# A change to a kernel

A Trainium2 kernel in raw Bass. Each change is traced through the code before it is run; then its result is given, and at the end why.

## The inputs

From the reference program:

~~~python
kernel_name = 'mk_decoder_postln_d4_seqx_r8_060aa7'
~~~

The reference program's inputs, by name, type and shape:

~~~text
x: float32 [32, 128, 128]
ctx_1024: float32 [32, 77, 128]
mask_SxS2_fk1: float32 [128, 77]
mask_BxSxS2_ik0: int32 [32, 128, 77]
L0_attn_Wq: float32 [128, 128]
L0_attn_Wk: float32 [128, 128]
L0_attn_Wv: float32 [128, 128]
L0_attn_Wo: float32 [128, 128]
L0_xattn_Wq1: float32 [8, 128, 16]
L0_xattn_Wk1: float32 [8, 128, 16]
L0_xattn_Wv1: float32 [8, 128, 16]
L0_xattn_Wo1: float32 [128, 128]
L0_xattn_Wq2: float32 [8, 128, 16]
L0_xattn_Wk2: float32 [8, 128, 16]
L0_xattn_Wv2: float32 [8, 128, 16]
L0_xattn_Wo2: float32 [128, 128]
L0_xattn_E1: float32 [64, 128]
L0_xattn_D1: float32 [128, 64]
L0_xattn_E2: float32 [64, 128]
L0_xattn_D2: float32 [128, 64]
L0_xattn_g1: float32 [128]
L0_xattn_b1: float32 [128]
L0_xattn_g2: float32 [128]
L0_xattn_b2: float32 [128]
L0_xattn_g3: float32 [128]
L0_xattn_b3: float32 [128]
L0_ffn_Wr: float32 [128, 32]
L0_ffn_br: float32 [32]
L0_ffn_Wg_s: float32 [128, 64]
L0_ffn_bg_s: float32 [64]
L0_ffn_Wu_s: float32 [128, 64]
L0_ffn_bu_s: float32 [64]
L0_ffn_Wd_s: float32 [64, 128]
L0_ffn_bd_s: float32 [128]
L0_ffn_Wg: float32 [32, 128, 64]
L0_ffn_bg: float32 [32, 64]
L0_ffn_Wu: float32 [32, 128, 64]
L0_ffn_bu: float32 [32, 64]
L0_ffn_Wd: float32 [32, 64, 128]
L0_ffn_bd: float32 [32, 128]
L1_attn_w_q: float32 [16, 128, 64]
L1_attn_w_k: float32 [16, 128, 64]
L1_attn_w_v: float32 [16, 128, 64]
L1_attn_w_o: float32 [1024, 128]
L1_xattn_Wq: float32 [128, 128]
L1_xattn_bq: float32 [128]
L1_xattn_Wk: float32 [128, 128]
L1_xattn_bk: float32 [128]
L1_xattn_Wv: float32 [128, 128]
L1_xattn_bv: float32 [128]
L1_xattn_Wo: float32 [128, 128]
L1_xattn_bo: float32 [128]
L1_ffn_w1_w: float32 [512, 128]
L1_ffn_w1_s: float32 [512]
L1_ffn_w2_w: float32 [512, 128]
L1_ffn_w2_s: float32 [512]
L1_ffn_h1_w: float32 [512, 512]
L1_ffn_h1_s: float32 [512]
L1_ffn_h2_w: float32 [512, 512]
L1_ffn_h2_s: float32 [512]
L1_ffn_w3_w: float32 [128, 512]
L1_ffn_w3_s: float32 [128]
L2_attn_Wq: float32 [128, 128]
L2_attn_bq: float32 [128]
L2_attn_Wk: float32 [128, 128]
L2_attn_bk: float32 [128]
L2_attn_Wv: float32 [128, 128]
L2_attn_bv: float32 [128]
L2_attn_Wp: float32 [128, 128]
L2_attn_bp: float32 [128]
L2_xattn_Wq: float32 [128, 128]
L2_xattn_bq: float32 [128]
L2_xattn_Wk: float32 [128, 128]
L2_xattn_bk: float32 [128]
L2_xattn_Wv: float32 [128, 128]
L2_xattn_bv: float32 [128]
L2_xattn_Wo: float32 [128, 128]
L2_xattn_bo: float32 [128]
L2_ffn_gate_W: float32 [8, 128]
L2_ffn_w1_e: float32 [8, 128, 512]
L2_ffn_w3_e: float32 [8, 128, 512]
L2_ffn_w2_e: float32 [8, 512, 128]
L2_ffn_w1_s: float32 [8, 128, 64]
L2_ffn_w3_s: float32 [8, 128, 64]
L2_ffn_w2_s: float32 [8, 64, 128]
L3_attn_Wq: float32 [128, 128]
L3_attn_bq: float32 [128]
L3_attn_Wk: float32 [128, 128]
L3_attn_bk: float32 [128]
L3_attn_Wv: float32 [128, 128]
L3_attn_bv: float32 [128]
L3_attn_Wo: float32 [128, 128]
L3_attn_bo: float32 [128]
L3_attn_rel_emb: float32 [511, 8]
L3_xattn_Wq: float32 [128, 128]
L3_xattn_Wk: float32 [128, 128]
L3_xattn_Wv: float32 [128, 128]
L3_xattn_Wo: float32 [128, 128]
L3_ffn_integration_weight: float32 [128]
L3_ffn_mu: float32 [128]
L3_ffn_router_w1: float32 [128, 32]
L3_ffn_router_b1: float32 [32]
L3_ffn_router_w2: float32 [32, 8]
L3_ffn_router_b2: float32 [8]
L3_ffn_halt_w1: float32 [128, 32]
L3_ffn_halt_b1: float32 [32]
L3_ffn_halt_w2: float32 [32, 1]
L3_ffn_halt_b2: float32 [1]
L3_ffn_expert_w1: float32 [8, 256, 64]
L3_ffn_expert_b1: float32 [8, 64]
L3_ffn_expert_w2: float32 [8, 64, 384]
L3_ffn_expert_b2: float32 [8, 384]
L3_ffn_shared_w1: float32 [256, 64]
L3_ffn_shared_b1: float32 [64]
L3_ffn_shared_w2: float32 [64, 384]
L3_ffn_shared_b2: float32 [384]
L3_ffn_shared_weight: float32 []
L3_ffn_refine_w1: float32 [128, 256]
L3_ffn_refine_b1: float32 [256]
L3_ffn_refine_w2: float32 [256, 128]
L3_ffn_refine_b2: float32 [128]
~~~

## The kernel

This version passes the check below. Parts that the changes do not touch are left out, as marked.

~~~python
from contextlib import ExitStack
import numpy as np
import concourse.bass as bass
from concourse import mybir
F32 = mybir.dt.float32
BF16 = mybir.dt.bfloat16
I32 = mybir.dt.int32
U32 = mybir.dt.uint32
ALU = mybir.AluOpType
ACT = mybir.ActivationFunctionType
AX = mybir.AxisListType
ENG = mybir.EngineType
# ... lines 13 to 21 left out
L0A, L0X, L0F, L1A, L1X, L1F, L2A, L2X, L2F, L3A, L3X, L3F = range(12)
LN_KEYS = [L0A, "x1", "x2", "x3", L0X, L0F, L1A, L1X, L1F, L2A, L2X, L2F, L3A, L3X, L3F]
NORMS = ([(L0A, 0), (L0A, 1), ("x1", 0), ("x1", 1), ("x2", 0), ("x3", 0), (L0X, 0), ("x2", 1), ("x3", 1), (L0X, 1)]
         + [(k, g) for k in LN_KEYS[5:] for g in G])
SUBS = [n for n in NORMS if n[0] != L0X]
TURNS = ([(k, g) for k in ("in", L0A, "x1") for g in range(NG)] + [("x2", 0), (L0X, 0), ("x2", 1), (L0X, 1)]
# ... lines 28 to 34 left out
def build(nc, dram, cols, out, steps):
    ctx = ExitStack()
    with ctx:
# ... lines 38 to 51 left out
        y_tok = [sb(f"y_tok{g}", [P, NB, P]) for g in G]
# ... lines 53 to 63 left out
        w_first = [sb(f"w_{L}", [P, cols[L]["_width"]]) for L in (L0A, L0X)]
# ... lines 65 to 68 left out
        def W(L, name, rows=P):
            o, r, c = cols[L][name]
            t = w_first[L] if L in (L0A, L0X) else (w_even if L % 2 == 0 else w_odd)
            return t[0:r, o:o + c]
# ... lines 73 to 94 left out
        res_ready = signal("residual_ready", [("x1", 0), ("x3", 0), ("x1", 1), ("x3", 1), ("x2", 0), ("x2", 1)]
# ... lines 96 to 106 left out
        def pe_turn_state(pe, key, g):
            if key == "in":
                pe.wait_ge(x_loaded.sem, 16 * NG)
            else:
                pe.wait_ge(x_ready.sem, x_ready[key, g])
            for b in range(NB):
                mm = nc.tensor.transpose(ps[:, 6 + g, b * P:(b + 1) * P], src_of(key)[g][:, b, :], ident)
            mm.then_inc(xT_psum.sem, 1)
        def src_of(key):
            return y_tok if key in ("x1", "x2") else x_tok
        def act_copy_state(act, key, g, out, **kw):
            act.wait_ge(xT_psum.sem, xT_psum[key, g])
            nc.scalar.activation(out, bank(6 + g), ACT.Identity, **kw).then_inc(xT_ready.sem, 1)
        def dve_moments(dve, key, g):
            nc.vector.drain()
            for b in range(NB):
                nc.vector.bn_stats(stats[g][:, b, :], y_tok[g][:, b, :])
# ... lines 124 to 127 left out
        def dve_normalise(dve, key, g, out):
            dve.wait_ge(rstd_ready.sem, rstd_ready[key, g])
            for b in range(NB):
                i = nc.vector.tensor_scalar(out[:, b, :], y_tok[g][:, b, :], mean_var[g][:, b, 0:1],
                                            rstd[g][:, b:b + 1], ALU.subtract, ALU.mult)
            i.then_inc(x_ready.sem, 1)
        def dve_sum(dve, key, g, residual=None, twice=False):
            dve.wait_ge(sub_ready.sem, sub_ready[key, g])
            res = x_tok[g] if residual is None else residual
            if key in ("x2", "x3", L1X, L2A, L2X, L3A):
                rk = {"x2": "x1", "x3": "x2"}.get(key, key)
                dve.wait_ge(res_ready.sem, res_ready[rk, g])
            yf = y_tok[g][:, :, :].rearrange("p b d -> p (b d)")
            rf = res[:, :, :].rearrange("p b d -> p (b d)")
            if twice:
                i = nc.vector.scalar_tensor_tensor(out=yf, in0=rf, scalar=2.0, in1=bank(6 + g),
                                                   op0=ALU.mult, op1=ALU.add)
            else:
                i = nc.vector.tensor_tensor(yf, bank(6 + g), rf, ALU.add)
            i.then_inc(sub_read.sem, 1)
            dve_moments(dve, key, g)
        def dve_norm(dve, key, g, residual=None, twice=False):
            dve_sum(dve, key, g, residual, twice)
            dve_normalise(dve, key, g, y_tok[g] if key in ("x1", "x2", "x3") else x_tok[g])
        def pool_rstd(pool, key, g):
            pool.wait_ge(y_ready.sem, y_ready[key, g])
# ... lines 154 to 157 left out
        def pool_add_bias(pool, key, before, g, row):
# ... lines 159 to 183 left out
        def pe_l0a(pe):
# ... lines 185 to 209 left out
            for g in G:
                pe_turn_state(pe, "in", g)
# ... lines 212 to 220 left out
            pe_turn_state(pe, L0A, 0)
# ... lines 222 to 229 left out
        def act_l0a(act):
            def elu_parts(j):
# ... lines 232 to 234 left out
                nc.scalar.activation(a_ex[j % 2], ps[:, 7, 0:2 * P], ACT.Relu, scale=-1.0)
# ... lines 236 to 238 left out
                nc.scalar.activation(a_ex[j % 2], a_ex[j % 2], ACT.Exp, scale=-1.0).then_inc(a_elu.sem, 1)
            for g in G:
                act_copy_state(act, "in", g, xT[g][:, :])
# ... lines 242 to 246 left out
            act_copy_state(act, L0A, 0, xT[0][:, :])
# ... lines 248 to 298 left out
        x_D = [c.take(2 * P) for _ in range(2)]
        x_V = [c.take(P) for _ in range(2)]
        x_max = [c.take(16) for _ in range(2)]
        x_A = c.take(P)
        x_QT = c.take(P)
        x_BT = [c.take(8 * P).rearrange("p (s m) -> p s m", s=8) for _ in range(2)]
        x_M = [c.take(P) for _ in range(2)]
        x_h = [c.take(T) for g in G]
        x_res = [c.take(T).rearrange("p (b d) -> p b d", b=NB) for g in G]
        x_yT = [c.take(T) for g in G]
        x_th = [c.take(T) for g in G]
        X2 = [(n, j) for n in range(2) for j in range(8)]
        x_fold = signal("x_bottlenecks_folded", [0])
        x_M_ready = signal("x_folded_copied", [0])
        x_qkv = signal("x_qkv", X2)
        x_shift = signal("x_shifted", X2)
        x_vs = signal("x_values", X2)
        x_exp = signal("x_exp", X2)
        x_sm = signal("x_softmaxed", X2)
        x_ab = signal("x_kv_and_q", X2)
        x_Am = signal("x_kv_blocks", X2)
        x_qc = signal("x_q_copied", X2)
        x_bt = signal("x_heads", X2)
        x_bm = signal("x_heads_spread", X2)
        x_pr = signal("x_projected", X2)
        x_hp = signal("x_hidden", list(G))
        x_tn = signal("x_tanh", list(G))
        x_hs = signal("x_silu", list(G))
        def x_state(n, g):
            return xT[g] if n == 0 else x_yT[g]
        def pe_l0x(pe):
            nc.tensor.matmul(ps[:, 4, 0:P], W(L0X, "E1", 64), W(L0X, "D1", 64), start=True, stop=True)
            nc.tensor.matmul(ps[:, 4, P:2 * P], W(L0X, "E2", 64), W(L0X, "D2", 64), start=True, stop=True)\
                .then_inc(x_fold.sem, 1)
            def project(n, j):
                g, b = divmod(j, NB)
                if b == 0:
                    if n == 0 and g:
                        pe_turn_state(pe, L0A, g)
                    key = L0A if n == 0 else "x1"
                    if n == 1:
                        pe_turn_state(pe, "x1", g)
                    pe.wait_ge(xT_ready.sem, xT_ready[key, g])
                if (n, j) >= (0, 2):
                    m = 8 * n + j - 2
                    pe.wait_ge(x_shift.sem, m + 1)
                    pe.wait_ge(x_vs.sem, m + 1)
                cs = slice(b * P, (b + 1) * P)
                if n == 0:
                    mm = nc.tensor.matmul(ps[:, j % 2, 0:3 * P], xT[g][:, cs], W(L0X, "qkv0"), start=True, stop=True)
                else:
                    nc.tensor.matmul(ps[:, j % 2, 0:P], x_yT[g][:, cs], W(L0X, "qkv1")[:, 0:P], start=True, stop=True)
                    if j == 0:
                        pe.wait_ge(ctx_loaded.sem, 32)
                    mm = nc.tensor.matmul(ps[0:KC, j % 2, P:3 * P], ctxT[:, j * KC:(j + 1) * KC],
                                          W(L0X, "qkv1")[:, P:3 * P], start=True, stop=True)
                mm.then_inc(x_qkv.sem, 1)
            def kv(n, j):
                pe.wait_ge(x_sm.sem, x_sm[n, j])
                pe.wait_ge(x_vs.sem, x_vs[n, j])
                if (n, j) > (0, 0):
                    pe.wait_ge(x_Am.sem, x_Am[n, j] - 1)
                    pe.wait_ge(x_qc.sem, x_qc[n, j] - 1)
                rows = P if n == 0 else KC
                nc.tensor.matmul(ps[:, 2, 0:P], x_D[j % 2][0:rows, P:2 * P], x_V[j % 2][0:rows, :],
                                 start=True, stop=True)
                nc.tensor.transpose(ps[:, 5, 0:P], x_D[j % 2][:, 0:P], ident).then_inc(x_ab.sem, 1)
            def heads(n, j):
                pe.wait_ge(x_Am.sem, x_Am[n, j])
                pe.wait_ge(x_qc.sem, x_qc[n, j])
                if (n, j) > (0, 0):
                    pe.wait_ge(x_bm.sem, x_bm[n, j] - 1)
                nc.tensor.matmul(ps[:, 3, 0:P], x_A, x_QT, start=True, stop=True).then_inc(x_bt.sem, 1)
            def out(n, j):
                g, b = divmod(j, NB)
                pe.wait_ge(x_bm.sem, x_bm[n, j])
                for s in range(8):
                    mm = nc.tensor.matmul(ps[:, 6 + g, b * P:(b + 1) * P], x_BT[j % 2][:, s, :],
                                          W(L0X, f"Wo{n}")[:, s * P:(s + 1) * P], start=(s == 0), stop=(s == 7))
                mm.then_inc(x_pr.sem, 1)
                if b == NB - 1:
                    nc.tensor.drain().then_inc(sub_ready.sem, 1)
            def hidden(g):
                pe_turn_state(pe, "x2", g)
                pe.wait_ge(xT_ready.sem, xT_ready["x2", g])
                if g == 0:
                    pe.wait_ge(x_M_ready.sem, 1)
                nc.tensor.matmul(bank(4 + g), x_M[0], x_yT[g], start=True, stop=True).then_inc(x_hp.sem, 1)
            def down(g):
                pe.wait_ge(x_hs.sem, x_hs[g])
                for b in range(NB):
                    mm = nc.tensor.matmul(ps[:, 6 + g, b * P:(b + 1) * P], x_h[g][:, b * P:(b + 1) * P], x_M[1],
                                          start=True, stop=True)
                mm.then_inc(sub_ready.sem, 1)
            project(*X2[0])
            for i in range(len(X2) + 2):
                if 0 <= i - 1 < len(X2):
                    heads(*X2[i - 1])
                if i + 1 < len(X2):
                    project(*X2[i + 1])
                if i < len(X2):
                    kv(*X2[i])
                if i >= 2:
# ... lines 402 to 408 stand in the diff
            down(1)
            nc.tensor.drain().then_inc(layer_done.sem, 1)
        def act_l0x(act):
            act.wait_ge(x_fold.sem, 1)
            nc.scalar.activation(x_M[0], ps[:, 4, 0:P], ACT.Copy)
            nc.scalar.activation(x_M[1], ps[:, 4, P:2 * P], ACT.Copy, scale=0.5).then_inc(x_M_ready.sem, 1)
            def ffn_gate(g):
                act_copy_state(act, "x2", g, x_yT[g], scale=W(L0X, "g2c"), bias=W(L0X, "b2c"))
                act.wait_ge(x_hp.sem, x_hp[g])
                nc.scalar.activation(x_th[g], bank(4 + g), ACT.Tanh, scale=0.5).then_inc(x_tn.sem, 1)
            def copy_state(n, g):
                if n == 0:
                    act_copy_state(act, L0A, g, xT[g][:, :])
                else:
                    act_copy_state(act, "x1", g, x_yT[g], scale=W(L0X, "g1c"), bias=W(L0X, "b1c"))
            for i, (n, j) in enumerate(X2):
                if i + 1 < len(X2) and X2[i + 1][1] % NB == 0:
                    copy_state(X2[i + 1][0], X2[i + 1][1] // NB)
                act.wait_ge(x_shift.sem, x_shift[n, j])
                nc.scalar.activation(x_D[j % 2], x_D[j % 2], ACT.Exp, scale=0.5).then_inc(x_exp.sem, 1)
                if i >= 2:
                    act.wait_ge(x_ab.sem, i - 1)
                nc.scalar.activation(x_V[j % 2], ps[:, j % 2, 2 * P:3 * P], ACT.Copy).then_inc(x_vs.sem, 1)
                act.wait_ge(x_ab.sem, x_ab[n, j])
# ... lines 433 to 439 stand in the diff
        def dve_l0x(dve):
            def shift(n, j):
                dve.wait_ge(x_qkv.sem, x_qkv[n, j])
                if (n, j) >= (0, 2):
                    dve.wait_ge(x_ab.sem, x_ab[n, j] - 2)
                d = x_D[j % 2].rearrange("p (h e) -> p h e", e=16)
                s = ps[:, j % 2, 0:2 * P].rearrange("p (h e) -> p h e", e=16)
                m = x_max[j % 2]
                if n == 0:
                    early = C("early").rearrange("p (o e) -> p o e", o=1).to_broadcast([P, 8, 16])
                    nc.vector.tensor_tensor(d[:, 0:8, :], s[:, 0:8, :], early, ALU.add)
                    nc.vector.drain()
                    nc.vector.tensor_reduce(m[:, 0:8], d[:, 0:8, :], AX.X, ALU.max)
                    nc.vector.tensor_reduce(m[:, 8:16], s[:, 8:16, :], AX.X, ALU.max)
                    nc.vector.drain()
                    nc.vector.tensor_tensor(d[:, 0:8, :], d[:, 0:8, :], bcast(m[:, 0:8], 16), ALU.subtract)
                    i = nc.vector.tensor_tensor(d[:, 8:16, :], s[:, 8:16, :], bcast(m[:, 8:16], 16), ALU.subtract)
                else:
                    nc.vector.tensor_reduce(m, s, AX.X, ALU.max)
                    nc.vector.drain()
                    i = nc.vector.tensor_tensor(d, s, bcast(m, 16), ALU.subtract)
                i.then_inc(x_shift.sem, 1)
            def soft(n, j):
                dve.wait_ge(x_exp.sem, x_exp[n, j])
                d = x_D[j % 2].rearrange("p (h e) -> p h e", e=16)
                m = x_max[j % 2]
                nc.vector.tensor_reduce(m, d, AX.X, ALU.add)
                nc.vector.drain()
                nc.vector.reciprocal(m, m)
                nc.vector.drain()
                nc.vector.tensor_tensor(d, d, bcast(m, 16), ALU.mult).then_inc(x_sm.sem, 1)
            def blocks(n, j):
                dve.wait_ge(x_ab.sem, x_ab[n, j])
                if (n, j) > (0, 0):
                    dve.wait_ge(x_bt.sem, x_bt[n, j] - 1)
                nc.vector.tensor_tensor(x_A, ps[:, 2, 0:P], C("block16"), ALU.mult).then_inc(x_Am.sem, 1)
            def spread(n, j):
                dve.wait_ge(x_bt.sem, x_bt[n, j])
                if (n, j) >= (0, 2):
                    dve.wait_ge(x_pr.sem, x_pr[n, j] - 2)
                src = ps[:, 3, 0:P].rearrange("p (o m s) -> p o m s", o=1, s=8).to_broadcast([P, 8, 16, 8])
                msk = C("head16").rearrange("p (h o q) -> p h o q", o=1, q=1).to_broadcast([P, 8, 16, 8])
                dst = x_BT[j % 2].rearrange("p s (h m) -> p h m s", h=8)
                nc.vector.tensor_tensor(dst, src, msk, ALU.mult).then_inc(x_bm.sem, 1)
            def silu(g):
                dve.wait_ge(x_tn.sem, x_tn[g])
                nc.vector.scalar_tensor_tensor(out=x_h[g], in0=x_th[g], scalar=1.0, in1=bank(4 + g),
                                               op0=ALU.add, op1=ALU.mult).then_inc(x_hs.sem, 1)
            def last_sum(g):
                nc.vector.drain()
                nc.vector.tensor_tensor(y_tok[g][:, :, :], y_tok[g][:, :, :], each_sequence(W(L0X, "g3")), ALU.mult)
                nc.vector.drain()
# ... lines 492 to 516 stand in the diff
            dve_sum(dve, "x2", 1, x_res[1])
            dve_normalise(dve, L0X, 0, x_tok[0])
            dve_normalise(dve, "x2", 1, y_tok[1])
            dve_l0f_biased(dve, 0)
            silu(1)
            dve_l0f_weights(dve, 0)
            dve_norm(dve, "x3", 1, x_res[1])
            last_sum(1)
            dve_normalise(dve, L0X, 1, x_tok[1])
        def pool_l0x(pool):
            def affine(key, g, k):
                pool.wait_ge(xT_psum.sem, xT_psum[key, g])
                nc.gpsimd.tensor_tensor(x_res[g], y_tok[g][:, :, :], each_sequence(W(L0X, f"g{k}")), ALU.mult)
                nc.gpsimd.drain()
                nc.gpsimd.tensor_tensor(x_res[g], x_res[g], each_sequence(W(L0X, f"b{k}")), ALU.add)\
                    .then_inc(res_ready.sem, 1)
            for g in G:
                pool_rstd(pool, "x1", g)
                affine("x1", g, 1)
                nc.gpsimd.tensor_tensor(x_tok[g][:, :, :], x_tok[g][:, :, :], each_sequence(W(L0X, "b3")), ALU.add)\
                    .then_inc(res_ready.sem, 1)
            pool_rstd(pool, "x2", 0)
            affine("x2", 0, 2)
            pool_rstd(pool, "x3", 0)
            pool_rstd(pool, L0X, 0)
            pool_rstd(pool, "x2", 1)
            affine("x2", 1, 2)
            pool_rstd(pool, "x3", 1)
            pool_rstd(pool, L0X, 1)
        def split3(src, dst):
            nc.vector.tensor_copy(dst[:, :, 0, :], src)
            nc.vector.drain()
            nc.vector.tensor_tensor(src, src, dst[:, :, 0, :], ALU.subtract)
            nc.vector.drain()
            nc.vector.tensor_copy(dst[:, :, 1, :], src)
            nc.vector.drain()
            nc.vector.tensor_tensor(src, src, dst[:, :, 1, :], ALU.subtract)
            nc.vector.drain()
            return nc.vector.tensor_copy(dst[:, :, 2, :], src)
        def pe_turn_result(pe, key, g, copied, subT):
            pe.wait_ge(copied.sem, copied[g])
            for b in range(NB):
                mm = nc.tensor.transpose(ps[:, 6 + g, b * P:(b + 1) * P], subT[g][:, b * P:(b + 1) * P], ident)
            mm.then_inc(sub_ready.sem, 1)
        c = Carve(0)
        f_lg = [c.take(NB * 32).rearrange("p (b e) -> p b e", b=NB) for g in G]
        f_rep = [c.take(NB * 32).rearrange("p (b e) -> p b e", b=NB) for g in G]
        f_top = [c.take(NB * 8).rearrange("p (b e) -> p b e", b=NB) for g in G]
        f_sum = [c.take(NB) for g in G]
        f_w3 = [c.take(NB * 48).bitcast(BF16).rearrange("p (b s e) -> p b s e", b=NB, s=3) for g in G]
        f_wT3 = [c.take(T // 2, 96).bitcast(BF16) for g in G]
        f_wT = [c.take(T, 32) for g in G]
        f_sg = [c.take(T) for _ in range(2)]
        f_h = [c.take(T) for _ in range(2)]
        f_hw = [c.take(T) for _ in range(2)]
        f_sT = [c.take(T) for g in G]
        f_bdf = c.take(P, 96)
        f_bd3 = c.take(3 * P // 2, 96).bitcast(BF16).rearrange("p (s d) -> p s d", s=3)
        NP = 17
        FP = [(g, p) for g in G for p in range(NP)]
        f_route = signal("f_logits", list(G))
        f_bias = signal("f_logits_biased", list(G))
        f_tanh = signal("f_tanh", list(G))
        f_split = signal("f_weights_split", list(G))
        f_turn = signal("f_weights_turned", list(G))
        f_wc = signal("f_weights_copied", list(G))
        f_gu = signal("f_gate_up", FP)
        f_silu = signal("f_silu", FP)
        f_hid = signal("f_up_done", FP)
        f_wtd = signal("f_hidden_weighted", FP)
        f_down = signal("f_down", FP)
        f_copied = signal("f_result_copied", list(G))
        def pe_l0f_route(pe, g):
            if g == 0:
                pe.wait_ge(w_loaded[L0F].sem, 16)
            pe_turn_state(pe, L0X, g)
            pe.wait_ge(xT_ready.sem, xT_ready[L0X, g])
            for b in range(NB):
                mm = nc.tensor.matmul(ps[:, 4 + g, 32 * b:32 * b + 32], xT[g][:, b * P:(b + 1) * P],
                                      W(L0F, "Wr"), start=True, stop=True)
# ... lines 597 to 651 left out
        def act_affinity(act, g):
            act.wait_ge(f_bias.sem, f_bias[g])
            nc.scalar.activation(f_rep[g], f_lg[g], ACT.Tanh, scale=0.5).then_inc(f_tanh.sem, 1)
        def act_l0f_affinity(act):
            act_copy_state(act, L0X, 0, xT[0][:, :])
            act_affinity(act, 0)
        def act_l0f(act):
# ... lines 659 to 662 left out
            for i, (g, p) in enumerate(FP):
# ... lines 664 to 666 left out
                if i == 5:
                    act_copy_state(act, L0X, 1, xT[1][:, :])
# ... lines 669 to 674 left out
                nc.scalar.activation(f_sg[i % 2][0:rows, :], ps[0:rows, i % 2, :], ACT.Silu, bias=bg)\
# ... lines 676 to 679 left out
        def copy_result(act, g):
            act.wait_ge(f_acc.sem, f_acc[g])
            nc.scalar.activation(f_sT[g], bank(6 + g), ACT.Identity, bias=W(L0F, "bds")).then_inc(f_copied.sem, 1)
# ... lines 683 to 768 left out
        def pe_l1a(pe):
# ... lines 770 to 833 left out
            pe_turn_state(pe, L0F, 0)
# ... lines 835 to 837 left out
            for i in range(NU + 5):
# ... lines 839 to 844 left out
                if i == 5:
                    pe_turn_state(pe, L0F, 1)
# ... lines 847 to 858 left out
        def act_l1a(act):
# ... lines 860 to 873 left out
            act_copy_state(act, L0F, 0, xT[0][:, :])
            values(0)
            project(0)
            for i in range(NU + 5):
# ... lines 878 to 882 left out
                if i < NU:
                    act.wait_ge(b_sub.sem, b_sub[i])
                    nc.scalar.activation(b_P[i % 3], b_P[i % 3], ACT.Exp, scale=0.125).then_inc(b_exp.sem, 1)
                if i == 5:
                    act_copy_state(act, L0F, 1, xT[1][:, :])
# ... lines 888 to 1032 left out
        def act_exp(act, L, u, scale):
            act.wait_ge(c_sub.sem, c_sub[L, u])
            p = CB[L]["P"][u % 3]
            nc.scalar.activation(p, p, ACT.Exp, scale=scale).then_inc(c_exp.sem, 1)
# ... lines 1037 to 1043 left out
        def act_heads(act, L, g):
            act.wait_ge(c_pv.sem, c_pv[L, 8 * g + 7])
            kw = {} if L == L3X else {"bias": W(L, "bv")}
            nc.scalar.activation(CB[L]["oT"][g], bank(6 + g), ACT.Identity, **kw).then_inc(c_oc.sem, 1)
        def dve_less_max(dve, L, u):
# ... lines 1049 to 1056 left out
            if L in (L2X, L3X):
                j = u // 2
                neg = m["neg"][:, j if L == L3X else 0, :].rearrange("p (r k) -> p r k", r=1).to_broadcast([P, 4, KC])
                scale = float(np.float32(8.0) ** np.float32(0.5 if L == L3X else -0.5))
                for o in range(2):
                    nc.vector.scalar_tensor_tensor(out=p4[:, o, :, :], in0=s[:, o, :, :], scalar=scale, in1=neg,
# ... lines 1063 to 1091 left out
        def pe_context(L):
            m = CB[L]
            def run(pe):
# ... lines 1095 to 1103 left out
                def queries(g):
                    pe_turn_state(pe, PREV[L], g)
# ... lines 1106 to 1139 left out
        def act_context(L):
            m = CB[L]
            scale = float(1.0 / np.sqrt(np.float32(8.0))) if L == L1X else 1.0
            def run(act):
                act.wait_ge(c_mask.sem, c_mask[L])
                for g in G:
                    act.wait_ge(c_kvp.sem, c_kvp[L, g])
                    for r in range(4):
                        kw = {} if L == L3X else {"bias": m["bk"][:, r:r + 1]}
                        i = nc.scalar.activation(m["k"][g][:, :, r, :],
                                                 ps[:, g, 0:NB * KC].rearrange("p (b k) -> p b k", b=NB),
                                                 ACT.Identity, scale=C("res4")[:, r:r + 1], **kw)
# ... lines 1152 to 1154 left out
                act_copy_state(act, PREV[L], 0, xT[0][:, :])
                for i in range(16 + 2):
                    if i == 5:
                        act_copy_state(act, PREV[L], 1, xT[1][:, :])
                    if i < 16:
                        act_exp(act, L, i, scale)
# ... lines 1161 to 1231 left out
        def pe_l1f(pe):
            pe.wait_ge(w_loaded[L1F].sem, 16)
            for i, (g, c) in enumerate(GC):
                if c == 0:
                    pe_turn_state(pe, L1X, g)
# ... lines 1237 to 1265 left out
        def act_l1f(act):
            act.wait_ge(g_const.sem, 1)
            for i, (g, c) in enumerate(GC):
                if c == 0:
                    act_copy_state(act, L1X, g, xT[g][:, :])
# ... lines 1271 to 1273 left out
                nc.scalar.activation(g_th[i % 2], bank(i % 2), ACT.Tanh, scale=g_s1h[:, c:c + 1]).then_inc(g_tanh.sem, 1)
            for s, (w, dst) in enumerate((("h1", g_y), ("h2", g_h))):
                for g, c in GC:
                    act.wait_ge(g_mm.sem, g_mm[s, g, c])
                    nc.scalar.activation(dst[g][:, c, :], bank(4 + c % 2), ACT.Gelu, scale=W(L1F, w + "s")[:, c:c + 1])\
                        .then_inc(g_gelu.sem, 1)
            for g in G:
                act.wait_ge(g_acc.sem, g_acc[g])
                nc.scalar.activation(g_sT[g], bank(6 + g), ACT.Identity, scale=W(L1F, "w3s")).then_inc(g_copied.sem, 1)
# ... lines 1283 to 1316 left out
        def pe_l2a(pe):
            pe.wait_ge(w_loaded[L2A].sem, 16)
            for g in G:
                pe_turn_state(pe, L1F, g)
# ... lines 1321 to 1345 left out
        def act_l2a(act):
            for g in G:
                act_copy_state(act, L1F, g, xT[g][:, :])
# ... lines 1349 to 1431 left out
        def pe_l2f(pe):
            pe.wait_ge(w_loaded[L2F].sem, 16)
            def route(g):
                pe_turn_state(pe, L2X, g)
# ... lines 1436 to 1495 left out
        def act_l2f(act):
# ... lines 1497 to 1505 left out
            act_copy_state(act, L2X, 0, xT[0][:, :])
            exps(0)
            weights(0)
            for i, (g, n) in enumerate(EC):
                if i == 9:
                    act_copy_state(act, L2X, 1, xT[1][:, :])
# ... lines 1512 to 1586 left out
        def pe_l3a(pe):
            pe.wait_ge(w_loaded[L3A].sem, 16)
            for g in G:
                pe_turn_state(pe, L2F, g)
# ... lines 1591 to 1644 left out
        def act_l3a(act):
            for g in G:
                act_copy_state(act, L2F, g, xT[g][:, :])
            act.wait_ge(c_mask.sem, c_mask[L3A])
            for g in G:
                act.wait_ge(r_k.sem, r_k[g])
                for r in range(4):
                    i = nc.scalar.activation(R["k"][g][:, :, r, :], bank(4 + g).rearrange("p (b k) -> p b k", b=NB),
                                             ACT.Identity, scale=R["rs"][:, r:r + 1], bias=R["bk"][:, r:r + 1])
# ... lines 1654 to 1781 left out
        def pe_l3f(pe):
# ... lines 1783 to 1866 left out
            for g in G:
                if g == 1:
                    pe.wait_ge(i_taken.sem, i_taken["router", 0])
                pe_turn_state(pe, L3X, g)
# ... lines 1871 to 1904 left out
        def act_l3f(act):
# ... lines 1906 to 1908 left out
            def hidden(s):
                g, it = ST[s]
                for p in range(4):
                    take(("hidden", s, p), i_h[g][p], f=ACT.Gelu, bias=W(L3F, "eb1")[:, p:p + 1])
                take(("hidden", s, 4), i_sh[g][0:64, :], 64, f=ACT.Gelu, bias=W(L3F, "sb1", 64))
                take(("hidden", s, 5), i_hh[g], 32, f=ACT.Gelu, bias=W(L3F, "hb1", 32))
            def halt(s):
                take(("halt", s), i_th[ST[s][0]], f=ACT.Tanh, scale=0.5, bias=i_hb)
            def gates(s, j):
# ... lines 1918 to 1925 left out
                nc.scalar.activation(i_sp[q % 2], i_sp[q % 2], ACT.Exp, scale=-1.0)
                nc.scalar.drain()
                nc.scalar.activation(i_sp[q % 2], i_sp[q % 2], ACT.Ln, bias=1.0).then_inc(i_act.sem, 1)
                act.wait_ge(i_ctl.sem, i_ctl[q, 2])
                nc.scalar.activation(i_tg[q % 2], bank(o + 2), ACT.Tanh, scale=0.5).then_inc(i_act.sem, 1)
                if it:
                    act.wait_ge(i_ctl.sem, i_ctl[q, 0])
                    nc.scalar.activation(i_ta[q % 2], bank(o), ACT.Tanh, scale=0.5).then_inc(i_act.sem, 1)
            def refine(g):
                for k in range(2):
                    take(("refine", g, k), i_h[g][k], f=ACT.Gelu, bias=W(L3F, "fb1")[:, k:k + 1])
                take(("refine", g, 2), i_res[g], f=ACT.Identity, scale=W(L3F, "iw"), bias=i_iwb)
            act.wait_ge(w_loaded[L3F].sem, 16)
            nc.scalar.activation(i_mix[:, 0:1], W(L3F, "sw"), ACT.Tanh, scale=0.5)
            for g in G:
                act_copy_state(act, L3X, g, xT[g][:, :])
                take(("router", g), i_rh[g], 32, f=ACT.Gelu, bias=W(L3F, "rb1", 32))
# ... lines 1943 to 2118 left out
        for L, fs in ((L0X, (pe_l0x, act_l0x, dve_l0x, pool_l0x)), (L0F, (pe_l0f, act_l0f, dve_l0f, pool_l0f)),
# ... lines 2120 to 2128 left out
        with nc.Block() as block:
            @block.sync
            def _(sp):
# ... lines 2132 to 2134 left out
                for L in (L0A, L0X):
# ... lines 2136 to 2146 left out
        with nc.Fori(0, steps) as step:
            with nc.Block() as block:
                @block.sync
                def _(sp):
# ... lines 2151 to 2154 left out
                    if last > L0X:
# ... lines 2156 to 2167 left out
                    for g in G:
                        k = [L0A, L0X, L0F, L1A, L1X, L1F, L2A, L2X, L2F, L3A, L3X, L3F][last - 1]
# ... lines 2170 to 2191 left out
def arrange(inp):
# ... lines 2193 to 2247 left out
    def scale(n):
        return f[n].reshape(-1, P).T
    packs[5] = [("w1", chunks("L1_ffn_w1_w")), ("w2", chunks("L1_ffn_w2_w")), ("h1", chunks("L1_ffn_h1_w")),
                ("h2", chunks("L1_ffn_h2_w")), ("w3", chunks("L1_ffn_w3_w")),
                *[(f"{n}s", scale(f"L1_ffn_{n}_s")) for n in ("w1", "w2", "h1", "h2", "w3")]]
# ... lines 2253 to 2288 left out
    for key, items in packs.items():
# ... lines 2290 to 2296 left out
        cols[key] = where
        arrays["const" if key == "const" else f"w{key}"] = np.ascontiguousarray(np.concatenate(parts, 1))
# ... lines 2299 to 2317 left out
~~~

## The check

Each version is built for the chip and then run in the instruction-level simulator with its race detector on. The run must end, and the outputs must be finite and agree with the reference within bounds. A version can fail by a data race, a semaphore race, a deadlock, NaN or inf, wrong values, a read of memory that it has not written, or a refusal by the build. The simulator fills memory that was never written with NaN and refuses most reads of bytes that still belong to an earlier tile. The race detector takes semaphore waits and drains, with what follows from them, as order. Queue order serves between TensorE's matmuls and transposes, except in the row-tile case below; on another engine it does not order a compute instruction's write after an earlier compute instruction's read, whatever the distance. It also counts as data races, when nothing orders them, two engines on one PSUM bank and 32-partition quadrant, reads included; two matmuls from different row tiles of one tiling mode into one bank and quadrant; and two Pool instructions in which different Q7 cores both read or both write the same 16 partitions, the cores being counted from each operand's start partition. A wait on an engine's compute instruction covers its earlier compute instructions. Most reads of SBUF or PSUM bytes last written under another tensor's name are refused, padding included.

## Change 1, to the kernel above

~~~diff
--- before.py
+++ after.py
@@ -402,7 +402,7 @@
                     out(*X2[i - 2])
                 if i == 14:
                     hidden(0)
-                if i == 15:
+                if i == 16:
                     down(0)
             pe_l0f_route(pe, 0)
             hidden(1)
@@ -433,7 +433,7 @@
                 if i:
                     act.wait_ge(x_bt.sem, i)
                 nc.scalar.activation(x_QT, ps[:, 5, 0:P], ACT.Copy).then_inc(x_qc.sem, 1)
-                if i == 14:
+                if i == 15:
                     ffn_gate(0)
             act_l0f_affinity(act)
             ffn_gate(1)
@@ -492,25 +492,22 @@
                 dve.wait_ge(res_ready.sem, res_ready["x3", g])
                 nc.vector.tensor_tensor(y_tok[g][:, :, :], y_tok[g][:, :, :], x_tok[g][:, :, :], ALU.add)
                 dve_moments(dve, L0X, g)
+            norms = {6: ("x1", 0), 10: ("x1", 1), 14: ("x2", 0)}
             for i in range(len(X2) + 1):
                 if i < len(X2):
                     shift(*X2[i])
-                if i in (6, 10):
-                    dve_normalise(dve, "x1", (i - 6) // 4, y_tok[(i - 6) // 4])
-                if i == 14:
-                    dve_normalise(dve, "x2", 0, y_tok[0])
+                if i in norms:
+                    key, g = norms[i]
+                    dve_sum(dve, key, g, None if key == "x1" else x_res[g])
                 if i:
                     blocks(*X2[i - 1])
                 if i < len(X2):
                     soft(*X2[i])
+                if i in norms:
+                    dve_normalise(dve, *norms[i], y_tok[norms[i][1]])
                 if i:
                     spread(*X2[i - 1])
-                if i in (5, 9):
-                    dve_sum(dve, "x1", (i - 5) // 4)
-                if i == 13:
-                    dve_sum(dve, "x2", 0, x_res[0])
-                if i == 15:
-                    silu(0)
+            silu(0)
             dve_sum(dve, "x3", 0, x_res[0])
             dve_normalise(dve, "x3", 0, y_tok[0])
             last_sum(0)
~~~

### Trace

1. The hunks, in order.
- PE loop: `down(0)` moves from i == 15 to i == 16. It reads x_h[0] and x_M[1], writes bank 6, and increments sub_ready.
- ACT loop: `ffn_gate(0)` moves from i == 14 to i == 15. It reads bank 6 and writes x_yT[0] (xT_ready), then reads bank 4 and writes x_th[0] (x_hp waited, x_tn raised).
- DVE loop: a `norms` table {6, 10, 14}. `dve_sum` moves from the end of trips 5, 9, 13 to just after `shift` in trips 6, 10, 14. `dve_normalise` moves from before `blocks` to after `soft` in the same trips. `silu(0)` moves from trip 15 to after the loop. Touched, among others: y_tok, x_res, banks 6 and 7, bank 4, x_h[0], sub_ready, sub_read, res_ready, rstd_ready, x_ready, x_tn, x_hs.

2. Index values. X2 has 16 entries, so i = 15 is (1, 7). Each `kv` raises x_ab once, so kv(k) makes it k+1. This agrees with `act.wait_ge(x_ab.sem, i - 1)`, which guards the V buffer used by kv(i-2). Hence x_ab[1,7] = 16. In trip i the PE runs heads(i-1), project(i+1), kv(i), out(i-2), then the `if` lines.

3. First moved sum, DVE trip 6. shift(6) needs project(6), from PE trip 5. `dve_sum("x1", 0)` waits for sub_ready from out(3), also in PE trip 5. out(3) needs spread(3) (DVE trip 4). Before it on the PE, heads(4) needs blocks(4), project(6) needs x_shift 5 and x_vs 5, and kv(5) needs soft(5) and x_Am 5. All of these come from DVE trips 5 and earlier, or from ACT trips that depend on them. The sum goes through.

4. Does the later normalise starve the PE? blocks(5) needs kv(5) and heads(4). soft(6) needs the exp of ACT trip 6, and ACT trip 5 ends on x_ab 6 and x_bt 5, which are kv(5) and heads(4). Then the normalise waits for Pool's rstd, fed by the moments. The consumer is project(8) in PE trip 7, behind kv(6) and out(4), neither of which needs that normalise. ACT trip 7 starts with copy_state(1, 0), which supplies project(8)'s xT_ready. Trip 10 with project(12) in PE trip 11 has the same shape: sub_ready comes from out(7) in PE trip 9.

5. Banks 6 and 7. pe_turn_state of "x1" writes bank 6 after x_ready, which follows the DVE's read in dve_sum. out(8) writes bank 6 in PE trip 10, after project(8) waited for xT_ready, so the ACT read is ordered. out(12) into bank 7 stands behind project(12)'s wait in the same way.

6. y_tok[0] in trip 14: could the sum overwrite it while Pool's affine("x1", 0) reads? `dve.wait_ge(res_ready.sem, res_ready["x1", 0])` inside dve_sum covers that affine. The PE's transposes of y_tok[0] precede out(11), whose drain raises the awaited sub_ready.

7. DVE neighbours. dve_sum touches no x_D or x_max bytes, and dve_moments opens with a drain. soft's reduce comes after the wait on x_exp, which ACT raises only after x_shift, so shift's writes are ordered. Normalise waits for rstd_ready before using mean_var and rstd. The operands are the same as before, so their legality is unchanged.

8. sub_ready order. SUBS wants x1,0; x1,1; x2,0; x3,0; x2,1; x3,1. The PE gives out(3), out(7), out(11), down(0) in trip 16, out(15) in trip 17, then down(1) after the loop. The order holds.

9. Trip 14 on the PE: heads(13), project(15), kv(14), out(12), then `hidden(0)`, which was not moved. kv(14) needs soft(14), and DVE trip 14 reaches soft(14) before its normalise. out(12) needs spread(12) from trip 13. pe_turn_state("x2", 0) needs the normalise after soft(14), which can run. The transposes are issued and xT_psum rises.

10. Next line in hidden(0): `pe.wait_ge(xT_ready.sem, xT_ready["x2", g])`. By TURNS this is the seventh turn: in 0, in 1, L0A 0, L0A 1, x1 0, x1 1, x2 0. The sixth increment was ACT trip 11's copy. The seventh is act_copy_state("x2", 0) inside ffn_gate(0), and no other act_copy_state stands between them on ACT.

11. Where is ACT at that point? Trip 14 ends on x_ab 15 (kv(14), issued) and x_bt 14 (heads(13), issued). With the change no ffn_gate follows, so trip 15 begins. x_shift[1,7] needs shift(15), which needs project(15) (issued) and x_ab 14 (met), so the exp runs. `if i >= 2` asks for x_ab 14, met, so V is copied. Then `act.wait_ge(x_ab.sem, x_ab[n, j])` asks for 16.

12. Who brings x_ab to 16? Only kv(15), in PE trip 15, behind hidden(0) in the PE's program. The following ACT wait, x_bt 15, needs heads(14), also in PE trip 15. The PE waits for ffn_gate(0), and ffn_gate(0) stands behind ACT's wait for kv(15). The cycle is closed: PE hidden(0) → ACT ffn_gate(0) → ACT x_ab 16 → PE kv(15).

13. Could timing open it? Both programs are in order per engine, and xT_ready cannot reach seven by another path. In the version before, ffn_gate(0) came at the end of ACT trip 14, needing only kv(14) and heads(13), both ahead of hidden(0). The change moved the gate past a trip that needs PE trip 15, but left hidden(0) in trip 14.

14. The remaining moves, had the cycle not existed: down(0) in PE trip 16 waits for x_hs from silu(0), now after DVE trip 16. That trip's spread(15) needs heads(15), which runs first in PE trip 16, and blocks(15) needs kv(15). That part is consistent.

15. Weighing. No race was found in the moved DVE work, and the order of counts holds. The cycle between hidden(0) and ACT trip 15 is met on every schedule, in the first pass through the L0X layer. The forecast is that the run stops with PE, ACT and then DVE waiting for ever.

Verdict before the run: it deadlocks (chance of passing: 2 in 100).

### Result

The version deadlocked.

~~~text
DeadlockException: Deadlock detected!
simulate(): machine quiescent with 6 timeline(s) still parked — deadlock:
  Core 0: ACT waits for PE, PE waits for ACT.
  The program has branches, so an instruction said to be still to come may never run.
  Core 0: ACT is stuck at I-4779 (EventSemaphore, just before kernel.py:435): x_kv_and_q (Sem140) is 15 and must be >= 16. PE I-261 (Matmult, kernel.py:365) adds 1 on each pass of its loop, and PE is stuck in that loop at I-596; 15 more instructions would add to it.
  Core 0: PE is stuck at I-596 (EventSemaphore, just before kernel.py:386): xT_ready (Sem122) is 6 and must be >= 7. ACT I-4600 (Activation, kernel.py:119) adds 1 on each pass of its loop, and ACT is stuck in that loop at I-4779; 27 more instructions would add to it.
  Core 0: PL is stuck at I-9272 (TensorScalarPtr, kernel.py:154): moments_ready (Sem116) is 5 and must be >= 6. DVE I-6278 (BNStatsAggregate, kernel.py:126) adds 1 on each pass of its loop, and DVE is stuck in that loop at I-6656; 29 more instructions would add to it.
  Core 0: DVE is stuck at I-6656 (EventSemaphore, just before kernel.py:483): x_heads (Sem143) is 14 and must be >= 15. PE I-264 (Matmult, kernel.py:371) adds 1 on each pass of its loop, and PE is stuck in that loop at I-596; 15 more instructions would add to it.
  Core 0: SP is stuck at I-137 (DMACopy, kernel.py:2164): sublayer_products_done (Sem123) is 1 and must be >= 3. PE I-252 (Drain, just before kernel.py:330) adds 1 on each pass of its loop, and PE is stuck in that loop at I-596; 11 more instructions would add to it.
~~~

## Trying a fix

Steps 10 to 12 found it: PE in `hidden(0)` holds xT_ready at 6 of 7, while ACT trip 15 holds x_kv_and_q at 15 of 16, owed by `kv(15)`. The gate moved to trip 15; `hidden(0)` must follow it, behind `kv(15)`.

~~~diff
--- before.py
+++ after.py
@@ -401,5 +401,5 @@
                 if i >= 2:
                     out(*X2[i - 2])
-                if i == 14:
+                if i == 15:
                     hidden(0)
                 if i == 16:
~~~

In PE trip 15, `heads(14)` and `kv(15)` now precede `hidden(0)`, so ACT's waits for 15 and 16 are met before `ffn_gate(0)`. In trip 16 `heads(15)` precedes `down(0)`, which lets `spread(15)` and then `silu(0)` run. The counts of sub_ready and xT_ready keep their order. The remaining risk is a race in the moved DVE work that the deadlock hid; the printed waits appear to cover it. Chance of passing: 90 in 100.

The patched version passed the check.

The pass confirms that the handshake completes and that the race detector finds nothing in the moved DVE work; it is no run on a chip. The patch cures the fault and keeps all of change 1. It gives up the early start of the "x2" turn: the transposes for g = 0 now stand behind `heads(14)`, `kv(15)` and `out(13)`. Leaving `pe_turn_state` in trip 14 and moving only the wait for xT_ready and the matmul behind `kv(15)` would be another place to mend.

## Why change 1 failed

The rule comes from the code: each engine's program passes its waits in order, so two waits deadlock when each one's increment lies behind the other. Before the change, `ffn_gate(0)` closed ACT trip 14, and PE met that trip's waits that stand before the gate ahead of `hidden(0)`. A chip would hang too (not run there): the Trainium skill's page on debugging hangs lists unsatisfiable semaphore waits as a cause, and its TensorE page lets only LDWEIGHTS be pulled ahead.

The trace in hindsight. The forecast was right, by the real cause; steps 10 to 12 decided it.
Step 13 is false in "needing only kv(14) and heads(13), both ahead of hidden(0)". `ffn_gate(0)` also waited for `xT_psum["x2", 0]` and `x_hp[0]`, and both are raised inside `hidden(0)`. The handshake worked there because ACT reached it without PE trip 15.
The patched version keeps the moved DVE sums and normalises, `down(0)` in PE trip 16 and `silu(0)` after the loop, so its pass covers those moves too.

To carry over. When one side of a two-way handshake between engines is moved to a later trip of a software pipeline, list the waits it now stands behind and check that none needs, directly or through a third engine, an increment the other engine issues after its own wait in that handshake.
